# Ternary weight quantisation: the DVE threshold and quantise path, and the ScalarE evacuation of the transposed weights

A Trainium2 kernel in raw Bass, reviewed for correctness before it was run.

## The reference

~~~python
import numpy as np
import jax
import jax.numpy as jnp
def _softmax(x, axis=-1):
    return jax.nn.softmax(x, axis=axis)
def _gelu(x):
    return jax.nn.gelu(x, approximate=True)
def _silu(x):
    return jax.nn.silu(x)
def _sigmoid(x):
    return jax.nn.sigmoid(x)
def _layernorm(x, axis=-1, eps=1e-05):
    m = jnp.mean(x, axis=axis, keepdims=True)
    v = jnp.var(x, axis=axis, keepdims=True)
    return (x - m) / jnp.sqrt(v + eps)
def _scatter_add(tgt, idx, src, axis=0):
    return tgt.at[idx].add(src)
def _segment_sum(src, seg, n):
    return jax.ops.segment_sum(src, seg, n)
kernel_name = 'mk_adaln_ffn_d1_seqx_r4_18b7fc'
def setup_inputs(seed: int=0):
    np.random.seed(seed)
    _w = jnp.asarray
    def _rec_inputs():
        import jax
        import jax.numpy as jnp
        _rk = jax.random.key(seed)
        x = -0.000125 + 0.9999 * jax.random.normal(jax.random.fold_in(_rk, 1), (64, 64, 1024), jnp.float32)
        _lenS = 64 - jax.random.randint(jax.random.fold_in(_rk, 7), (64,), 0, max(1, 64 // 4) + 1, jnp.int32)
        _lenS2 = 64 - jax.random.randint(jax.random.fold_in(_rk, 8), (64,), 0, max(1, 64 // 4) + 1, jnp.int32)
        cond_128 = 0.0061147 + 1.02565 * jax.random.normal(jax.random.fold_in(_rk, 11), (64, 128), jnp.float32)
        return (x, cond_128)
    x, cond_128 = _rec_inputs()
    def _L0_cond_setup():
        import jax, jax.numpy as jnp
        import numpy as np
        K = 8
        T = 1.0
        D_EMBD = 128
        IN_C = 64
        OUT_C = 64
        BS = 32
        H = 1024
        HID = 128
        key = jax.random.key(seed)
        ks = jax.random.split(key, 10)
        s = lambda fan_in: 1.0 / np.sqrt(fan_in)
        return {'x': jax.random.normal(ks[0], (BS, IN_C, H), dtype=jnp.float32), 'embedding': jax.random.normal(ks[1], (BS, D_EMBD), dtype=jnp.float32), 'W0': jax.random.normal(ks[2], (D_EMBD, HID), dtype=jnp.float32) * s(D_EMBD), 'b0': jnp.zeros((HID,), dtype=jnp.float32), 'W1': jax.random.normal(ks[3], (HID, HID), dtype=jnp.float32) * s(HID), 'b1': jnp.zeros((HID,), dtype=jnp.float32), 'W2': jax.random.normal(ks[4], (HID, K), dtype=jnp.float32) * s(HID), 'b2': jnp.zeros((K,), dtype=jnp.float32), 'weight': jax.random.normal(ks[5], (K, OUT_C, IN_C, 1), dtype=jnp.float32) * s(IN_C), 'bias_k': jax.random.normal(ks[6], (K, OUT_C), dtype=jnp.float32) * 0.1}
    _L0_cond_all = _L0_cond_setup()
    _L0_cond_in = {k: v for k, v in _L0_cond_all.items() if k in ('W0', 'b0', 'W1', 'b1', 'W2', 'b2', 'weight', 'bias_k')}
    del _L0_cond_all
    def _L0_ffn_setup():
        import jax, jax.numpy as jnp
        import numpy as np
        EPS = 1e-05
        def _bitlinear(x, w):
            scale = jnp.mean(jnp.abs(w))
            q = jnp.round(jnp.clip(w / (scale + EPS), -1.0, 1.0))
            deq = q * scale
            return x @ deq.T
        key = jax.random.key(seed)
        k1, k2, k3, k4 = jax.random.split(key, 4)
        B, S, H, I = (4, 512, 1024, 2752)
        return {'hidden_states': jax.random.normal(k1, (B, S, H), dtype=jnp.float32), 'w_gate': jax.random.normal(k2, (I, H), dtype=jnp.float32) * 0.02, 'w_up': jax.random.normal(k3, (I, H), dtype=jnp.float32) * 0.02, 'w_down': jax.random.normal(k4, (H, I), dtype=jnp.float32) * 0.02}
    _L0_ffn_all = _L0_ffn_setup()
    _L0_ffn_in = {k: v for k, v in _L0_ffn_all.items() if k in ('w_gate', 'w_up', 'w_down')}
    del _L0_ffn_all
    return {'x': x, 'cond_128': cond_128, 'L0_cond_W0': _L0_cond_in['W0'], 'L0_cond_b0': _L0_cond_in['b0'], 'L0_cond_W1': _L0_cond_in['W1'], 'L0_cond_b1': _L0_cond_in['b1'], 'L0_cond_W2': _L0_cond_in['W2'], 'L0_cond_b2': _L0_cond_in['b2'], 'L0_cond_weight': _L0_cond_in['weight'], 'L0_cond_bias_k': _L0_cond_in['bias_k'], 'L0_ffn_w_gate': _L0_ffn_in['w_gate'], 'L0_ffn_w_up': _L0_ffn_in['w_up'], 'L0_ffn_w_down': _L0_ffn_in['w_down']}
def reference(x, cond_128, L0_cond_W0, L0_cond_b0, L0_cond_W1, L0_cond_b1, L0_cond_W2, L0_cond_b2, L0_cond_weight, L0_cond_bias_k, L0_ffn_w_gate, L0_ffn_w_up, L0_ffn_w_down):
    import jax
    import jax.numpy as jnp
    def _L0_cond_ref(x, embedding, W0, b0, W1, b1, W2, b2, weight, bias_k):
        import jax, jax.numpy as jnp
        import numpy as np
        K = 8
        T = 1.0
        D_EMBD = 128
        IN_C = 64
        OUT_C = 64
        BS = 32
        H = 1024
        HID = 128
        h = jax.nn.gelu(embedding @ W0 + b0, approximate=False)
        h = jax.nn.gelu(h @ W1 + b1, approximate=False)
        att = jax.nn.softmax((h @ W2 + b2) / T, axis=-1)
        agg_w = jnp.einsum('bk,koi->boi', att, weight[..., 0])
        agg_b = att @ bias_k
        out = jnp.einsum('boi,bih->boh', agg_w, x) + agg_b[:, :, None]
        return out
    def _L0_ffn_ref(hidden_states, w_gate, w_up, w_down):
        import jax, jax.numpy as jnp
        import numpy as np
        EPS = 1e-05
        def _bitlinear(x, w):
            scale = jnp.mean(jnp.abs(w))
            q = jnp.round(jnp.clip(w / (scale + EPS), -1.0, 1.0))
            deq = q * scale
            return x @ deq.T
        gate = _bitlinear(hidden_states, w_gate)
        up = _bitlinear(hidden_states, w_up)
        inter = gate * up
        out = _bitlinear(inter, w_down)
        return out
    x = x + _L0_ffn_ref(_L0_cond_ref(x, cond_128, L0_cond_W0, L0_cond_b0, L0_cond_W1, L0_cond_b1, L0_cond_W2, L0_cond_b2, L0_cond_weight, L0_cond_bias_k), L0_ffn_w_gate, L0_ffn_w_up, L0_ffn_w_down)
    return x
_drawn_inputs = setup_inputs
def setup_inputs(seed=0):
    import zlib
    import numpy as np
    out = dict(_drawn_inputs(seed))
    spreads = {'L0_cond_b0': (0.0, 0.8), 'L0_cond_b1': (0.0, 2.0), 'L0_cond_b2': (0.0, 2.0)}
    factors = {'cond_128': 7.162,
     'L0_cond_W0': 6.831,
     'L0_cond_W1': 6.348,
     'L0_cond_W2': 6.016,
     'L0_cond_weight': 2.848,
     'L0_cond_bias_k': 8.0,
     'L0_ffn_w_gate': 2.936,
     'L0_ffn_w_up': 2.809,
     'L0_ffn_w_down': 2.813}
    for name, (base, spread) in spreads.items():
        noise = np.random.default_rng([zlib.crc32(name.encode()), seed]).standard_normal(out[name].shape)
        drawn = base * np.exp(spread * noise) if base else spread * noise
        out[name] = jnp.asarray(drawn.astype(out[name].dtype))
    for name, factor in factors.items():
        out[name] = (out[name] * factor).astype(out[name].dtype)
    return out
~~~

## The kernel before

This version passed the check below.

Parts that the change does not touch are left out, as marked.

~~~python
import concourse.bass as bass
from concourse import mybir
from contextlib import ExitStack
def adaln_ternary_ffn(nc: bass.Bass, x, cond, w0, b0, w1, b1, w2, b2, wk, bias_k, w_gate, w_up, w_down, out):
    f32, bf16, f16, f8, i32 = (mybir.dt.float32, mybir.dt.bfloat16, mybir.dt.float16,
                               mybir.dt.float8e4, mybir.dt.int32)
    ALU, ACT, AX = mybir.AluOpType, mybir.ActivationFunctionType, mybir.AxisListType
    P = 128
    B, C, H = x.shape
    F = w_gate.shape[0]
    NK = wk.shape[0]
    EPS = 1e-5
    TOK = 512
    NT = TOK // P
    NC = B * C // TOK
    BC = TOK // C
    KH = H // P
    FT = F // P
    FR = F - FT * P
    assert FR == 64 and C == 64
    GU = 2 * FT + 1
    UP = FT + 1
    HB = H // TOK
    DN = NT * HB
    OO = P // NK
    OG = C // OO
    CT = 1024
    DP = -(-F // CT)
    L1_LOG = 13
    PROD = 2.0 ** -15
    EXPONENT = 0x7F800000
    NG, ND = FT + 1, KH * DP
    NQ = 2 * NG + ND
    tiles = []
    for w, order in ((w_gate, range(NG)), (w_up, [FT, *range(FT)])):
        for f in order:
            rows = min(P, F - f * P)
            tiles.append((w[f * P:f * P + rows, :], rows, H))
    for r in range(KH):
        for m in range(DP):
            cols = min(CT, F - m * CT)
            tiles.append((w_down[r * P:(r + 1) * P, m * CT:m * CT + cols], P, cols))
    SLOTS = ([("xr", t) for t in range(4)] + [("raw", 0)], [("wd", i) for i in range(5)],
             [("wu", i) for i in range(5)], [("inter", i) for i in range(3, 10)], [("ys", i) for i in range(4)])
    base, wd, wu, it, yy = SLOTS
    loads = []
    loads += [(n, True, True, s) for n, s in enumerate(wd + base + it + wu)]
    loads += [(NG + m, True, False, s) for m, s in zip((19, 20, 21), wd)]
    held = wd[3:] + base + wd[:3] + yy + [("prod", 0)] + it[3:]
    loads += [(NG + m, True, True, s) for m, s in zip([*range(4, 19), *range(4)], held)]
    loads += [(NG + m, False, True, s) for m, s in zip((19, 20, 21), held)]
    HOLD = 9
    loads += [(2 * NG + n, True, False, (base[1:] + wd[:3])[i % 7]) for i, n in enumerate(range(HOLD, ND))]
    last = yy + [base[4], base[3], base[1], base[2], base[0]]
    loads += [(2 * NG + n, True, True, s) for n, s in enumerate(last)]
    loads += [(2 * NG + n, False, True, last[(n - HOLD) % HOLD]) for n in range(HOLD, ND)]
    def hidden(n):
        return n if n < NG else (n - 1) % NG
# ... lines 59 to 61 left out
    SUM_DVE = (0, 1, 7, 10, 17, 20)
# ... lines 63 to 66 left out
    NM = 4
    SCD = 3
    HALF = TOK // 2
    KQ = KH // 2
    NPR = FT // 2
    NS = NPR + 1
    RING = 3
    BLK = KQ * P
    PART = 7 * BLK
    FIRST = 2
    A11, A21, A12, A22, S1, S2, S3, S4 = range(8)
    GRP = NPR // 2
    NCB = 2 * NPR + 1 + NPR
    OPERAND = {"P1": A11, "P6": S2, "P5": S1, "P2": A12, "P7": S3, "P4": A22, "P3": S4}
    SLOT = {"P1": 0, "P2": 1, "P4": 2, "P5": 3, "P6": 4, "P7": 5, "P3": 6}
    QUADS = ("P1", 0), ("P1", 1), ("P5", 0), ("P6", 0), ("P6", 1), ("P5", 1), ("P7", 0), ("P7", 1)
    DOWN = (QUADS + (("P4", 0), ("P4", 1), ("P3", 0), ("P2", 0), ("P2", 1), ("P3", 1)),
            QUADS + (("D", 0), ("D", 1), ("P4", 0), ("P4", 1), ("P3", 0), ("P2", 0), ("P2", 1), ("P3", 1)))
    ND2 = len(DOWN[0]) + len(DOWN[1])
    CHAIN = {"P1": "B", "P6": "B", "P7": "B", "P4": "B", "P2": "B", "P5": "C", "P3": "C", "D": "D"}
    AFTER = {"P6": "P1", "P7": "P6", "P4": "P7", "P2": "P4", "P3": "P5"}
    OUT = {"P1": (0, 0), "P2": (0, 0), "P6": (0, 1), "P3": (0, 1), "P4": (2, 0), "P7": (2, 1), "P5": (2, 1), "D": (2, 1)}
    BLOCK = {"P1": 0, "P6": 1, "P5": 2, "P2": 3, "P7": 4, "P4": 5, "P3": 6}
# ... lines 90 to 118 left out
    with ctx:
        def sb(name, shape, dt):
            return ctx.enter_context(nc.sbuf_tensor(name, shape, dt))
        def sem(name):
            return ctx.enter_context(nc.semaphore(name))
# ... lines 124 to 129 left out
        yp = sb("yp", [P, KH, 2, TOK], f16)
        ys = sb("ys", [P, KH, TOK], f32)
        xa = sb("xa", [P, NT, H], f32)
        xr = sb("xr", [P, NT, H], f32)
        aT = sb("aT", [P, B // 2, C], f32)
        ablk = sb("ablk", [P, NT, P], f32)
        biasb = sb("biasb", [B, C], f32)
        bbc = sb("bbc", [P, TOK], f32)
        prod = sb("prod", [P, 2, TOK], f32)
        g_r = sb("g_r", [P, TOK], f32)
        hi_r = sb("hi_r", [P, TOK], f16)
        ab = sb("ab", [P, 2, TOK], bf16)
        l1 = sb("l1", [P, TOK], bf16)
        p2 = sb("p2", [P, TOK], f32)
        p2b = l1[0:1, :]
        scl = bbc
        raw5 = sb("raw5", [P, CT], f32)
        msk = sb("msk", [P, NM, CT], f8)
        junk = msk[:, :, :].rearrange("p m n -> p (m n)").bitcast(bf16)
        identb = sb("identb", [P, P], bf16)
        onesb = sb("onesb", [P, P], bf16)
        ones = sb("ones", [P, P], f32)
        attT = sb("attT", [NK, B], f32)
        biask = sb("biask", [NK, C], f32)
        wsum = sb("wsum", [P, ND], f32)
        tot = sb("tot", [P, 3], f32)
        mean = sb("mean", [P, 3], f32)
        thr = sb("thr", [P, 3], f32)
        nthr = sb("nthr", [P, 3], f32)
        kk = sb("kk", [P, 3], f32)
        p2t = sb("p2t", [P, NT], f32)
        osc = sb("osc", [P, NT], f32)
        def slot(which, i):
            if which == "xr":
                return xr[:, i, :]
            if which == "raw":
                return raw5[:, :]
            if which == "prod":
                return prod[:, :, :].rearrange("p a n -> p (a n)")
            if which == "inter":
                return inter[:, 2 * i:2 * i + 2, :].rearrange("p a n -> p (a n)")
            if which == "ys":
                return ys[:, 2 * i:2 * i + 2, :].rearrange("p a n -> p (a n)")
            w = {"wu": wuT, "wd": wdT}[which][:, :, :].rearrange("p a n -> p (a n)")
            return w[:, i * 4 * CT:(i + 1) * 4 * CT].bitcast(f32)
        def raw(e):
            n, _, _, s = loads[e]
            return slot(*s)[0:tiles[n][1], 0:tiles[n][2]]
        def part(f, i):
            return inter[:, f, :].bitcast(f16)[:, i * TOK:(i + 1) * TOK]
        def early(n):
            return inter[:, n, :]
        w0_sb, w1_sb = early(0)[:, 0:P], early(0)[:, P:2 * P]
        w2_sb = early(0)[:, 2 * P:2 * P + NK]
        b0_sb, b1_sb = early(0)[:, 272:273], early(0)[:, 273:274]
        b2_sb = early(0)[0:B, 280:280 + NK]
# ... lines 186 to 196 left out
        attd = inter[:, 4:6, :].rearrange("p h (o b) -> p h o b", b=B // 2)
        def agg_copy(copy, h, g, done):
            half = B // 4
            src = ps[g][:, :].rearrange("p (o t e) -> p o t e", o=OO, e=2)
            dst = aT[:, :, :].rearrange("p t (o g) -> p o t g", g=OG)
            for e in range(2):
                copy(dst[e * C:(e + 1) * C, :, h * half:(h + 1) * half, g],
                     src[e * C:(e + 1) * C, :, :, e]).then_inc(done, 1)
        def bias_row(c):
            return biasd[bass.ds(c * BC, BC), :].rearrange("b o -> (b o)").unsqueeze(0).broadcast_to([P, TOK])
# ... lines 207 to 209 left out
        ps = [ctx.enter_context(nc.psum_tensor(f"ps{i}", [P, TOK], f32)) for i in range(8)]
        GUB, DNB, YB = ps[0:4], ps[4:6], ps[6:8]
        PB, PC, PA, WRB = (ps[0], ps[1]), (ps[2], ps[3]), ps[4], ps[5]
        DBANK = ({"B": (ps[5], ps[4]), "C": (ps[0], ps[2])},
                 {"B": (ps[1], ps[4]), "C": (ps[3], ps[5]), "D": (ps[0], ps[2])})
        wcomb = nc.dram_tensor("wcomb", [NS, 2, P, PART // 4], f32).ap()
        dcomb = nc.dram_tensor("dcomb", [NPR, P, PART // 4], f32).ap()
        biasd = nc.dram_tensor("biasd", [B, C], f32).ap()
# ... lines 218 to 245 left out
        PAIRW = PART * 2 // 4
# ... lines 247 to 261 left out
        ps8 = [p[:, :].bitcast(f8) for p in ps]
        def quantised(n):
            rows, cols = tiles[n][1:]
            src, buf = raw(q_load[n]), msk[0:rows, n % NM, :]
            both = cols // (2 * P) * 2 * P
            parts = [(src[:, 0:both].rearrange("p (i c) -> p i c", i=2),
                      buf[:, 0:both].rearrange("p (c i) -> p i c", i=2))]
            if cols > both:
                parts.append((src[:, both:cols], buf[:, both:2 * cols - both].rearrange("p (c i) -> p i c", i=2)[:, 0, :]))
            return parts
        s_cond = sem("s_cond")
        s_cond2 = sem("s_cond2")
        s_cond3 = sem("s_cond3")
        s_ident0 = sem("s_ident0")
        s_ident = sem("s_ident")
        s_pe = sem("s_pe")
        s_cv = sem("s_cv")
        s_ca = sem("s_ca")
        s_agg = sem("s_agg")
        s_aggv = sem("s_aggv")
        s_agg1 = sem("s_agg1")
        slots = sorted({s for _, _, _, s in loads})
        s_raw = {s: sem(f"s_raw_{s[0]}{s[1]}") for s in slots}
        s_sum_act = sem("s_sum_act")
        s_sum_dve = sem("s_sum_dve")
        s_tot = sem("s_tot")
        s_totm = sem("s_totm")
        s_mean = sem("s_mean")
        s_thr = sem("s_thr")
        s_gtv = sem("s_gtv")
        s_q = sem("s_q")
        s_t = sem("s_t")
        s_te = sem("s_te")
        s_x = sem("s_x")
        s_xr = sem("s_xr")
        s_ablk = sem("s_ablk")
        s_bb = sem("s_bb")
        s_bbv = sem("s_bbv")
        s_bst = sem("s_bst")
        s_bias = sem("s_bias")
        s_y = sem("s_y")
        s_yv = sem("s_yv")
        s_abs = sem("s_abs")
        s_l1 = sem("s_l1")
        s_norm = sem("s_norm")
        s_pos = sem("s_pos")
        s_p2 = sem("s_p2")
        s_p2b = sem("s_p2b")
        s_scl = sem("s_scl")
        s_p2T = sem("s_p2T")
        s_p2v = sem("s_p2v")
        s_osc = sem("s_osc")
        s_ysc = sem("s_ysc")
        s_yscp = sem("s_yscp")
        s_yhi = sem("s_yhi")
        s_ylo = sem("s_ylo")
        s_gu = sem("s_gu")
# ... lines 319 to 361 left out
        def _(sp):
# ... lines 363 to 380 left out
            for e, (n, _, _, s) in enumerate(loads):
                if e in small:
                    for dst, src in small[e][1]:
                        sp.dma_start(dst, src).then_inc(small[e][0], 16)
                if e == 4:
                    load_x(0)
# ... lines 387 to 410 left out
            def ring_load(p):
                at = (p % RING) * 2 * PART
                if p < NPR:
                    dst = wg_flat[:, at:at + 2 * PART].bitcast(f32).rearrange("p (h n) -> p h n", h=2)
                    sp.dma_start(dst, wcomb[p].rearrange("h p n -> p h n")).then_inc(s_ring[p % RING], 16)
                else:
                    sp.dma_start(wg_flat[:, at:at + PART].bitcast(f32), wcomb[p, 0]).then_inc(s_ring[p % RING], 16)
# ... lines 418 to 421 left out
            def down_load(g):
                dst = wd_flat[:, 0:GRP * PART].bitcast(f32).rearrange("p (q n) -> p q n", q=GRP)
                sp.dma_start(dst, dcomb[g * GRP:(g + 1) * GRP].rearrange("q p n -> p q n")).then_inc(s_wd, 16)
            def pairs(c):
                for p in range(RING, NS):
                    sp.wait_ge(s_m3, NS * (c - FIRST) + p - RING + 1)
# ... lines 428 to 466 left out
        def _(pool):
# ... lines 468 to 484 left out
            for k in range(SCD, KH):
                nc.gpsimd.tensor_tensor(ys[:, k, :], ys[:, k, :], scl[:, :], ALU.mult).then_inc(s_yscp, 1)
            def chunk(c):
                pool.wait_ge(s_y, KH * c + KH)
# ... lines 489 to 492 left out
            for i in range(NCB):
                pool.wait_ge(s_comb, i + 1)
                dst = wcomb[i // 2, i % 2] if i <= 2 * NPR else dcomb[i - 2 * NPR - 1]
                nc.gpsimd.dma_start(dst, stage(i).bitcast(f32)).then_inc(s_wst[i % 2], 16)
            with pool.Fori(2, NC - 1) as c:
                chunk(c)
        @block.tensor
        def _(pe):
# ... lines 501 to 619 left out
            def product(c, p, what):
# ... lines 621 to 661 left out
                for h in range(2 if p < NPR else 1):
                    out = bank[:, h * HALF:(h + 1) * HALF]
                    for k in range(KQ):
                        w = ring(p, h, BLOCK[what], k)
                        for i in range(2):
                            last = nc.tensor.matmul(out, w, operand(i, OPERAND[what])[:, k, :],
                                                    start=(start and h + k + i == 0), stop=(k == KQ - 1 and i == 1),
                                                    skip_group_check=True)
                last.then_inc(s_done[what], 1)
            def rest(c):
                waited(c)
                for k in range(KH):
                    for i in range(2):
                        last = mm(WRB[:, :].rearrange("p (t n) -> p t n", t=2), wrT[:, k, :], both_halves(i, k),
                                  start=(k + i == 0), stop=(k == KH - 1 and i == 1))
                last.then_inc(s_wr, 1)
            def leftover(bank, t, n, start):
                cols, rows = slice(n * TOK, (n + 1) * TOK), slice(t * P, (t + 1) * P)
# ... lines 680 to 683 left out
            def down_group(c, g, more):
                n, done = NS * (c - FIRST), DN * FIRST + ND2 * (c - FIRST) + g * len(DOWN[0])
                for d, (what, j) in enumerate(DOWN[g]):
# ... lines 687 to 710 left out
                    else:
# ... lines 712 to 721 left out
                        if g and what in ("P2", "P3", "P4"):
                            last = leftover(bank, OUT[what][0] + j, OUT[what][1], False)
                    last.then_inc(s_dn, 1)
                    if more and g and d == 4:
                        norms_T(c + 1)
# ... lines 727 to 740 left out
            for what, n in order0:
# ... lines 742 to 745 left out
                elif what == "G":
                    if n == 0:
                        pe.wait_ge(s_te, 1)
                    else:
                        pe.wait_ge(s_te, n + 1)
                    group(0, n)
                elif what == "U":
                    pe.wait_ge(s_te, NG + n + 1)
                    group(0, FT + n)
            for k in range(KH):
# ... lines 756 to 763 left out
            chunk(1, True)
            def pairs(c, more):
                for p in range(NS):
                    if p == GRP + 1:
# ... lines 768 to 790 left out
        def _(act):
# ... lines 792 to 798 left out
            def hi_y(c, k):
                if isinstance(c, int) and c == 0 and k >= SCD:
                    act.wait_ge(s_yscp, k - SCD + 1)
                else:
                    act.wait_ge(s_ysc, KH * c + k + 1 - (0 if isinstance(c, int) and c == 0 else KH - SCD))
                nc.scalar.copy(yp[:, k, 0, :], ys[:, k, :]).then_inc(s_yhi, 1)
            def residual(c, t):
                act.wait_ge(s_x, 16 * (c + 1))
                if isinstance(c, int) and c == 0:
                    act.wait_ge(s_q, 1 + max(n for n, e in q_load.items() if loads[e][3] == ("xr", t)))
                else:
                    act.wait_ge(s_st[t], 16 * HB * c)
                nc.scalar.copy(xr[:, t, :], xa[:, t, :]).then_inc(s_xr, 1)
            def raw_sum(i):
                e = summed[i]
# ... lines 814 to 822 left out
                nc.scalar.activation(dst[0:rows, 0:tiles[n][2]], raw(e), ACT.Abs,
                                     accum_out=wsum[0:rows, col:col + 1]).then_inc(s_sum_act, 1)
            act.wait_ge(s_pe, 2)
            nc.scalar.activation(h1, ps[1][:, 0:B], ACT.Gelu, bias=b0_sb).then_inc(s_ca, 1)
            act.wait_ge(s_pe, 3)
            nc.scalar.activation(h2, ps[2][:, 0:B], ACT.Gelu, bias=b1_sb).then_inc(s_ca, 1)
            act.wait_ge(s_cv, 3)
            nc.scalar.activation(ex, lg, ACT.Exp, bias=nmx, accum_out=esum).then_inc(s_ca, 1)
            raw_sum(2)
            act.wait_ge(s_bb, 1)
            nc.scalar.copy(biasb[:, :], ps[6][0:B, 0:C]).then_inc(s_bbv, 1)
            raw_sum(3)
            act.wait_ge(s_bbv, 1)
            nc.scalar.dma_start(biasd, biasb[:, :]).then_inc(s_bst, 16)
            act.wait_ge(s_bst, 16)
            nc.scalar.dma_start(bbc[:, :], bias_row(0)).then_inc(s_bias, 16)
            def copy_T(n):
                act.wait_ge(s_t, n + 1)
                bank = ps8[4 + n % 2]
                pairs = bank[:, 0:KH * P].rearrange("p (q f i) -> p i q f", f=P, i=2)
                def blocks(dst):
                    return dst.rearrange("p (i q) f -> p i q f", i=2)
                if n < 2 * NG:
                    f = hidden(n)
                    if f < FT:
                        dst = (wgT, wuT)[n // NG][:, :, f * P:(f + 1) * P]
                    else:
                        dst = wrT[:, :, (n // NG) * FR:(n // NG + 1) * FR]
                    rows = tiles[n][1]
                    nc.scalar.copy(blocks(dst), pairs[:, :, :, 0:rows], saturate=False).then_inc(s_te, 1)
                    return
                r, m = divmod(n - 2 * NG, DP)
                f0, nf = m * (CT // P), min(CT // P, FT - m * (CT // P))
                last = nc.scalar.copy(blocks(wdT[:, f0:f0 + nf // 2 * 2, r * P:(r + 1) * P]),
                                      pairs[:, :, 0:nf // 2, :], saturate=False)
                if f0 + nf == FT:
                    nc.scalar.copy(wdT[:, FT - 1, r * P:(r + 1) * P], pairs[:, 0, nf // 2, :], saturate=False)
                    for h in range(2):
                        last = nc.scalar.copy(wdT[h * FR:(h + 1) * FR, FT, r * P:(r + 1) * P],
                                              pairs[0:FR, 0, nf // 2 + 1, :], saturate=False)
                last.then_inc(s_te, 1)
            for n in (4, 5, 6, 8, 9):
                raw_sum(n)
            for k, n in enumerate((11, 12, 13, 14, 15, 16, 18, 19)):
                magnitudes(0, k)
                raw_sum(n)
            raw_sum(21)
            for g in range(OG):
                act.wait_ge(s_agg, OG + g + 1)
                agg_copy(nc.scalar.copy, 1, g, s_agg1)
            for k in range(KH):
                hi_y(0, k)
            copy_T(0)
            def gate(c, f):
                act.wait_ge(s_gu, GU * c + f + 1)
                if f == 0 and not (isinstance(c, int) and c == 0):
                    act.wait_ge(s_dn, DN * c)
                if isinstance(c, int) and c == 0:
                    for n, e in q_load.items():
                        if loads[e][3] == ("inter", f // 2):
                            act.wait_ge(s_q, n + 1)
                nc.scalar.copy(inter[:, f, :], GUB[f % 4][:, :]).then_inc(s_gv, 1)
            def up(c, u):
                if u == 0:
                    act.wait_ge(s_gu, GU * c + FT + 1)
                    if isinstance(c, int) and c == 0:
                        before = [n for what, n in order0[:order0.index(("U", 0))] if what == "S"]
                        act.wait_ge(s_sum_act, sum(on_act[:max(before) + 1]))
                    nc.scalar.copy(g_r[C:P, :], GUB[FT % 4][0:C, :]).then_inc(s_gr, 1)
                    act.wait_ge(s_uv, UP * c + 1)
                    nc.scalar.copy(hi_r[C:P, :], prod[C:P, 0, :]).then_inc(s_hir, 1)
                    nc.scalar.copy(inter_r[0:C, :], prod[C:P, 0, :]).then_inc(s_uhi, 1)
                else:
                    act.wait_ge(s_uv, UP * c + u + 1)
                    nc.scalar.copy(part(u - 1, 0), prod[:, u % 2, :]).then_inc(s_uhi, 1)
            for what, n in order0:
                if what == "T" and n:
# ... lines 900 to 922 left out
            def hi_quarters(c):
                act.wait_ge(s_ysc, KH * c + SCD)
                for s in range(8):
                    if s >= S1:
                        act.wait_ge(s_sy, 4 * (c - FIRST) + {S1: 1, S2: 3, S3: 3, S4: 4}[s])
                    nc.scalar.copy(operand(0, s), quarter(s)).then_inc(s_yhi, 1)
            chunk(1, True)
            def width(p):
                return TOK if p < NPR else HALF
            def copy_p1(c, p):
                n, w = NS * (c - FIRST) + p, width(p)
                act.wait_ge(s_m1, n + 1)
                if p or not (isinstance(c, int) and c == FIRST):
                    act.wait_ge(s_c11, n)
                nc.scalar.copy(t1[:, 0:w], PB[p % 2][:, 0:w]).then_inc(s_t1, 1)
            def copy_p16(c, p):
                n, w = NS * (c - FIRST) + p, width(p)
                act.wait_ge(s_m6, n + 1)
                if p >= 2:
                    act.wait_ge(s_c12, n - 1)
                nc.scalar.copy(q6[p % 2][:, 0:w], PB[p % 2][:, 0:w]).then_inc(s_q6, 1)
            def copy_p167(c, p):
                n, w = NS * (c - FIRST) + p, width(p)
                act.wait_ge(s_m7, n + 1)
                if p:
                    act.wait_ge(s_c22, n)
                nc.scalar.copy(q67[:, 0:w], PB[p % 2][:, 0:w]).then_inc(s_q67, 1)
            def gate21(c, p):
                act.wait_ge(s_m4, NS * (c - FIRST) + p + 1)
                if p:
                    act.wait_ge(s_i21, NS * (c - FIRST) + p)
                elif not (isinstance(c, int) and c == FIRST):
                    act.wait_ge(s_last, c - FIRST)
                nc.scalar.copy(g21, PB[p % 2][:, 0:HALF]).then_inc(s_g21, 1)
            def hi_blocks(c, p):
                act.wait_ge(s_i12, NPR * (c - FIRST) + p + 1)
                nc.scalar.copy(pair_parts(p, 0, 0, 3), blocks4[p % 2][:, HALF:4 * HALF]).then_inc(s_hiA, 1)
            def hi_sums(c, p):
                act.wait_ge(s_sums, 4 * (NPR * (c - FIRST) + p) + 4)
                nc.scalar.copy(pair_parts(p, 0, 3, 4), sums).then_inc(s_hiS, 1)
            def hi_rest(c):
                act.wait_ge(s_wr, c - FIRST + 1)
                nc.scalar.copy(g_r[C:P, :], WRB[0:C, :]).then_inc(s_gr, 1)
                act.wait_ge(s_uvr, c - FIRST + 1)
                nc.scalar.copy(hi_r[C:P, :], blocks4[0][C:P, TOK:2 * TOK]).then_inc(s_hir, 1)
                nc.scalar.copy(inter_r[0:C, :], blocks4[0][C:P, TOK:2 * TOK]).then_inc(s_uhi, 1)
            def pairs(c, more):
                for p in range(NS):
                    copy_p1(c, p)
# ... lines 972 to 985 left out
                act.wait_ge(s_last, c - FIRST + 1)
                nc.scalar.copy(f_last[0], blocks4[0][:, 0:TOK]).then_inc(s_uhi, 1)
                if more:
                    hi_quarters(c + 1)
# ... lines 990 to 994 left out
        def _(dve):
            V = nc.vector
# ... lines 997 to 1005 left out
            dve.wait_ge(s_pe, 4)
            V.tensor_tensor(lg, ps[3][0:B, 0:NK], b2_sb, ALU.add).then_inc(s_cv, 1)
            dve.wait_ge(s_cv, 2)
            V.tensor_reduce(nmx, lg, AX.X, ALU.max, negate=True).then_inc(s_cv, 1)
            dve.wait_ge(s_ca, 3)
            V.reciprocal(rsum, esum).then_inc(s_cv, 1)
            dve.wait_ge(s_cv, 4)
            V.tensor_scalar(att, ex, rsum, None, ALU.mult).then_inc(s_cv, 1)
            V.tensor_reduce(mask, ident.rearrange("p (k o) -> p o k", o=OO), AX.X, ALU.add).then_inc(s_cv, 1)
            dve.wait_ge(s_cv, 5)
            V.tensor_copy(attr.rearrange("b (k o) -> b k o", o=OO),
# ... lines 1017 to 1022 left out
            for h in range(2):
                V.tensor_tensor(attd[:, h, :, :],
                                attrT[:, h * B // 2:(h + 1) * B // 2].unsqueeze(1).broadcast_to([P, OO, B // 2]),
                                mask.unsqueeze(2).broadcast_to([P, OO, B // 2]), ALU.mult).then_inc(s_cv, 1)
            for g in range(OG):
                dve.wait_ge(s_agg, g + 1)
# ... lines 1029 to 1034 left out
            def conv(c, k):
                dve.wait_ge(s_y, KH * c + k + 1)
                if k == 0:
                    dve.wait_ge(s_bias, 16 * (c + 1))
                    if not (isinstance(c, int) and c == 0):
                        dve.wait_ge(s_yhi, KH * c)
                        dve.wait_ge(s_ylo, KH * c)
                V.tensor_tensor(ys[:, k, :], YB[k % 2][:, :], bbc[:, :], ALU.add).then_inc(s_yv, 1)
                if k >= 1:
                    add_l1(c, k - 1)
                if k == KH - 1:
                    add_l1(c, k)
            def add_l1(c, k):
# ... lines 1048 to 1052 left out
                else:
                    dve.wait_ge(s_l1, KH * c + k)
                    V.tensor_tensor(l1[:, :], l1[:, :], ab[:, k % 2, :], ALU.add).then_inc(s_l1, 1)
            def scales(c):
                dve.wait_ge(s_norm, c + 1)
                V.tensor_scalar(p2[:, :], YB[0][:, :], 2.0 ** -60, None, ALU.max).then_inc(s_pos, 1)
                dve.wait_ge(s_pos, c + 1)
                V.tensor_scalar(p2[:, :].bitcast(i32), p2[:, :].bitcast(i32), EXPONENT, None,
                                ALU.bitwise_and).then_inc(s_p2, 1)
                dve.wait_ge(s_p2, c + 1)
                V.tensor_scalar(scl[:, :].bitcast(i32), p2[:, :].bitcast(i32), -1.0,
                                float((2 * 127 + L1_LOG) << 23), ALU.mult, ALU.add).then_inc(s_scl, 1)
                V.tensor_copy(p2b[:, :], p2[0:1, :]).then_inc(s_p2b, 1)
                dve.wait_ge(s_scl, c + 1)
            def scale_y(c, k):
                V.tensor_tensor(ys[:, k, :], ys[:, k, :], scl[:, :], ALU.mult).then_inc(s_ysc, 1)
            def split_y(c, k):
                dve.wait_ge(s_yhi, KH * c + k + 1)
                V.tensor_tensor(yp[:, k, 1, :], ys[:, k, :], yp[:, k, 0, :], ALU.subtract).then_inc(s_ylo, 1)
            def out_scales(c):
                dve.wait_ge(s_p2T, c + 1)
                V.tensor_copy(p2t[:, :], YB[1][:, 0:NT]).then_inc(s_p2v, 1)
            def out_scales2(c):
                dve.wait_ge(s_p2v, c + 1)
                dve.wait_ge(s_kk, 3)
                V.scalar_tensor_tensor(osc[:, :], p2t[:, :], kk[:, 2:3], p2t[:, :],
                                       ALU.mult, ALU.mult).then_inc(s_osc, 1)
            def partition_sums(m, n):
                i = (NG, 2 * NG, NQ)[m]
                dve.wait_ge(s_sum_act, sum(on_act[:i]))
                dve.wait_ge(s_sum_dve, i - sum(on_act[:i]))
                V.tensor_reduce(tot[:, m:m + 1], wsum[:, 0:n], AX.X, ALU.add).then_inc(s_tot, 1)
            def threshold(m):
                dve.wait_ge(s_totm, m + 1)
                V.tensor_scalar(mean[:, m:m + 1], YB[0][:, 0:1], 1.0 / (F * H), None, ALU.mult).then_inc(s_mean, 1)
                dve.wait_ge(s_mean, m + 1)
                V.tensor_scalar(nthr[:, m:m + 1], mean[:, m:m + 1], EPS, -0.5, ALU.add, ALU.mult)
                V.tensor_scalar(thr[:, m:m + 1], mean[:, m:m + 1], EPS, 0.5, ALU.add, ALU.mult).then_inc(s_thr, 1)
                dve.wait_ge(s_thr, m + 1)
            def quantise(n):
                m, e = min(n // NG, 2), q_load[n]
                rows = tiles[n][1]
                raw_arrived(dve, e)
                if n >= NM:
                    dve.wait_ge(s_t, n - NM + 1)
                for src, dst in quantised(n):
                    last = V.tensor_scalar(dst, src, thr[0:rows, m:m + 1], None, ALU.is_gt, saturate=False)
                last.then_inc(s_gtv, 1)
                dve.wait_ge(s_gtv, n + 1)
                for src, dst in quantised(n):
                    last = V.scalar_tensor_tensor(dst, src, nthr[0:rows, m:m + 1], dst, ALU.is_lt, ALU.subtract,
                                                  saturate=False)
                last.then_inc(s_q, 1)
            def weight_scales():
                V.tensor_scalar(kk[:, 0:1], mean[:, 0:1], -(2.0 ** -(2 * L1_LOG)) / PROD, None, ALU.mult).then_inc(s_kk, 1)
                dve.wait_ge(s_kk, 1)
                V.tensor_tensor(kk[:, 1:2], kk[:, 0:1], mean[:, 1:2], ALU.mult).then_inc(s_kk, 1)
                dve.wait_ge(s_kk, 2)
                V.tensor_tensor(kk[:, 2:3], kk[:, 1:2], mean[:, 2:3], ALU.mult).then_inc(s_kk, 1)
            def product(c, u):
                dve.wait_ge(s_gu, GU * c + FT + u + 1)
                if u >= 2:
                    dve.wait_ge(s_uhi, UP * c + u - 1)
                    dve.wait_ge(s_ulo, UP * c + u - 1)
                elif not (isinstance(c, int) and c == 0):
                    dve.wait_ge(s_uhi, UP * c)
                    dve.wait_ge(s_ulo, UP * c)
                bank = GUB[(FT + u) % 4]
                if u == 0:
                    dve.wait_ge(s_gr, c + 1)
                    V.scalar_tensor_tensor(prod[C:P, 0, :], bank[C:P, :], PROD, g_r[C:P, :],
                                           ALU.mult, ALU.mult).then_inc(s_uv, 1)
                else:
                    dve.wait_ge(s_gv, FT * c + u)
                    V.scalar_tensor_tensor(prod[:, u % 2, :], bank[:, :], PROD, inter[:, u - 1, :],
                                           ALU.mult, ALU.mult).then_inc(s_uv, 1)
            def split(c, u):
                if u == 0:
                    dve.wait_ge(s_hir, c + 1)
                    dve.wait_ge(s_uhi, UP * c + 1)
                    if not (isinstance(c, int) and c == 0):
                        dve.wait_ge(s_dn, DN * c)
                    V.tensor_tensor(inter_r[C:P, :], prod[C:P, 0, :], hi_r[C:P, :], ALU.subtract).then_inc(s_ulo, 1)
                else:
                    dve.wait_ge(s_uhi, UP * c + u + 1)
                    V.tensor_tensor(part(u - 1, 1), prod[:, u % 2, :], part(u - 1, 0),
                                    ALU.subtract).then_inc(s_ulo, 1)
            def output(c, d):
                t, n = d // HB, d % HB
# ... lines 1142 to 1145 left out
                V.scalar_tensor_tensor(xr[:, t, cols], DNB[d % 2][:, :], osc[:, t:t + 1], xr[:, t, cols],
                                       ALU.mult, ALU.add).then_inc(s_o, 1)
            for k in range(KH):
                conv(0, k)
# ... lines 1150 to 1190 left out
            def combine(i):
# ... lines 1192 to 1200 left out
                if i < 2:
                    dve.wait_ge(s_te, NQ)
                else:
                    dve.wait_ge(s_wst[i % 2], 16 * (i // 2))
                V.tensor_tensor(st[:, 2, :, :], b12, b11, ALU.subtract, saturate=False).then_inc(s_cmb, 1)
                V.tensor_tensor(st[:, 4, :, :], b22, b12, ALU.subtract, saturate=False)
                dve.wait_ge(s_cmb, 2 * i + 1)
                V.tensor_tensor(st[:, 1, :, :], b22, st[:, 2, :, :], ALU.subtract, saturate=False).then_inc(s_cmb, 1)
                for b, src in ((0, b11), (3, b21), (6, b22)):
                    V.tensor_copy(st[:, b, :, :].bitcast(f16), src.bitcast(f16))
                dve.wait_ge(s_cmb, 2 * i + 2)
                V.tensor_tensor(st[:, 5, :, :], b21, st[:, 1, :, :], ALU.subtract, saturate=False).then_inc(s_comb, 1)
            def lo_quarter(c, s):
                dve.wait_ge(s_yhi, KH * c + s + 1)
                V.tensor_tensor(operand(1, s), quarter(s), operand(0, s), ALU.subtract).then_inc(s_ylo, 1)
            def sum_quarter(c, s):
                if s == S1:
                    dve.wait_ge(s_ysc, KH * c + SCD)
                    dve.wait_ge(s_ulo, UP * FIRST + 2 * (c - FIRST))
                    V.tensor_tensor(quarter(S1), quarter(A21), quarter(A22), ALU.add).then_inc(s_sy, 1)
                elif s == S3:
                    dve.wait_ge(s_sy, 4 * (c - FIRST) + 1)
                    dve.wait_ge(s_ylo, KH * c + A21 + 1)
                    V.tensor_tensor(quarter(S3), quarter(A11), quarter(A21), ALU.subtract).then_inc(s_sy, 1)
                elif s == S2:
                    dve.wait_ge(s_sy, 4 * (c - FIRST) + 2)
                    V.tensor_tensor(quarter(S2), quarter(S1), quarter(A11), ALU.subtract).then_inc(s_sy, 1)
                else:
                    dve.wait_ge(s_sy, 4 * (c - FIRST) + 3)
                    dve.wait_ge(s_ylo, KH * c + A12 + 1)
                    V.tensor_tensor(quarter(S4), quarter(A12), quarter(S2), ALU.subtract).then_inc(s_sy, 1)
            def outputs(c, more):
                output(c, 0)
# ... lines 1234 to 1288 left out
            def c11(c, p):
# ... lines 1290 to 1296 left out
                elif later(c):
                    dve.wait_ge(s_last, c - FIRST)
                V.tensor_tensor(rr if p < NPR else g21, PA[:, 0:w], t1[:, 0:w], ALU.add).then_inc(s_c11, 1)
            def i11(c, p):
                dve.wait_ge(s_c11, NS * (c - FIRST) + p + 1)
# ... lines 1302 to 1307 left out
                else:
                    dve.wait_ge(s_comb, NCB)
                V.scalar_tensor_tensor(a_block(p, A11), rr[:, u], PROD, rr[:, g], ALU.mult, ALU.mult).then_inc(s_i11, 1)
            def c22(c, p):
                n, w = NS * (c - FIRST) + p, width(p)
# ... lines 1313 to 1448 left out
_INS = ['x', 'cond_128', 'L0_cond_W0', 'L0_cond_b0', 'L0_cond_W1', 'L0_cond_b1', 'L0_cond_W2', 'L0_cond_b2',
        'L0_cond_weight', 'L0_cond_bias_k', 'L0_ffn_w_gate', 'L0_ffn_w_up', 'L0_ffn_w_down']
_OUTS = [((64, 64, 1024), 'float32')]
def kernel(**inputs):
# ... lines 1453 to 1458 left out
    for name in _INS:
        a = _np.ascontiguousarray(inputs[name])
        arrays[f"in_{name}_dram"] = a
        args.append(nc.dram_tensor(f"in_{name}_dram", a.shape, _mybir.dt.from_np(a.dtype), kind="ExternalInput").ap())
    for i, (shape, dtype) in enumerate(_OUTS):
        dt = _mybir.dt.from_np(_np.dtype(dtype))
        args.append(nc.dram_tensor(f"out_{i}_dram", shape, dt, kind="ExternalOutput").ap())
# ... lines 1466 to 1469 left out
~~~

## The change

The change replaces the two comparison passes that made each ternary weight tile with one multiply. Each raw tile is scaled by -2^-9/(mean+eps) and written as fp8e4, whose smallest step is 2^-9, so the cast itself rounds to the nearest integer multiple. The transposed tile is then turned into -1, 0 or +1 by a Sign activation as ScalarE evacuates it from PSUM. This halves VectorE's work per weight tile and drops one semaphore wait per tile.

~~~diff
--- before.py
+++ after.py
@@ -27,8 +27,9 @@
     CT = 1024
     DP = -(-F // CT)
     L1_LOG = 13
     PROD = 2.0 ** -15
+    QUANTUM = 2.0 ** -9
     EXPONENT = 0x7F800000
     NG, ND = FT + 1, KH * DP
     NQ = 2 * NG + ND
     tiles = []
@@ -153,10 +154,10 @@
         biask = sb("biask", [NK, C], f32)
         wsum = sb("wsum", [P, ND], f32)
         tot = sb("tot", [P, 3], f32)
         mean = sb("mean", [P, 3], f32)
-        thr = sb("thr", [P, 3], f32)
-        nthr = sb("nthr", [P, 3], f32)
+        unit = sb("unit", [P, 3], f32)
+        per_unit = sb("per_unit", [P, 3], f32)
         kk = sb("kk", [P, 3], f32)
         p2t = sb("p2t", [P, NT], f32)
         osc = sb("osc", [P, NT], f32)
         def slot(which, i):
@@ -286,10 +287,10 @@
         s_sum_dve = sem("s_sum_dve")
         s_tot = sem("s_tot")
         s_totm = sem("s_totm")
         s_mean = sem("s_mean")
-        s_thr = sem("s_thr")
-        s_gtv = sem("s_gtv")
+        s_unit = sem("s_unit")
+        s_per = sem("s_per")
         s_q = sem("s_q")
         s_t = sem("s_t")
         s_te = sem("s_te")
         s_x = sem("s_x")
@@ -848,19 +849,20 @@
                         dst = (wgT, wuT)[n // NG][:, :, f * P:(f + 1) * P]
                     else:
                         dst = wrT[:, :, (n // NG) * FR:(n // NG + 1) * FR]
                     rows = tiles[n][1]
-                    nc.scalar.copy(blocks(dst), pairs[:, :, :, 0:rows], saturate=False).then_inc(s_te, 1)
+                    nc.scalar.activation(blocks(dst), pairs[:, :, :, 0:rows], ACT.Sign, saturate=False).then_inc(s_te, 1)
                     return
                 r, m = divmod(n - 2 * NG, DP)
                 f0, nf = m * (CT // P), min(CT // P, FT - m * (CT // P))
-                last = nc.scalar.copy(blocks(wdT[:, f0:f0 + nf // 2 * 2, r * P:(r + 1) * P]),
-                                      pairs[:, :, 0:nf // 2, :], saturate=False)
+                last = nc.scalar.activation(blocks(wdT[:, f0:f0 + nf // 2 * 2, r * P:(r + 1) * P]),
+                                            pairs[:, :, 0:nf // 2, :], ACT.Sign, saturate=False)
                 if f0 + nf == FT:
-                    nc.scalar.copy(wdT[:, FT - 1, r * P:(r + 1) * P], pairs[:, 0, nf // 2, :], saturate=False)
+                    nc.scalar.activation(wdT[:, FT - 1, r * P:(r + 1) * P], pairs[:, 0, nf // 2, :], ACT.Sign,
+                                         saturate=False)
                     for h in range(2):
-                        last = nc.scalar.copy(wdT[h * FR:(h + 1) * FR, FT, r * P:(r + 1) * P],
-                                              pairs[0:FR, 0, nf // 2 + 1, :], saturate=False)
+                        last = nc.scalar.activation(wdT[h * FR:(h + 1) * FR, FT, r * P:(r + 1) * P],
+                                                    pairs[0:FR, 0, nf // 2 + 1, :], ACT.Sign, saturate=False)
                 last.then_inc(s_te, 1)
             for n in (4, 5, 6, 8, 9):
                 raw_sum(n)
             for k, n in enumerate((11, 12, 13, 14, 15, 16, 18, 19)):
@@ -1085,24 +1087,20 @@
             def threshold(m):
                 dve.wait_ge(s_totm, m + 1)
                 V.tensor_scalar(mean[:, m:m + 1], YB[0][:, 0:1], 1.0 / (F * H), None, ALU.mult).then_inc(s_mean, 1)
                 dve.wait_ge(s_mean, m + 1)
-                V.tensor_scalar(nthr[:, m:m + 1], mean[:, m:m + 1], EPS, -0.5, ALU.add, ALU.mult)
-                V.tensor_scalar(thr[:, m:m + 1], mean[:, m:m + 1], EPS, 0.5, ALU.add, ALU.mult).then_inc(s_thr, 1)
-                dve.wait_ge(s_thr, m + 1)
+                V.tensor_scalar(unit[:, m:m + 1], mean[:, m:m + 1], EPS, -1.0 / QUANTUM, ALU.add, ALU.mult).then_inc(s_unit, 1)
+                dve.wait_ge(s_unit, m + 1)
+                V.reciprocal(per_unit[:, m:m + 1], unit[:, m:m + 1]).then_inc(s_per, 1)
+                dve.wait_ge(s_per, m + 1)
             def quantise(n):
                 m, e = min(n // NG, 2), q_load[n]
                 rows = tiles[n][1]
                 raw_arrived(dve, e)
                 if n >= NM:
                     dve.wait_ge(s_t, n - NM + 1)
                 for src, dst in quantised(n):
-                    last = V.tensor_scalar(dst, src, thr[0:rows, m:m + 1], None, ALU.is_gt, saturate=False)
-                last.then_inc(s_gtv, 1)
-                dve.wait_ge(s_gtv, n + 1)
-                for src, dst in quantised(n):
-                    last = V.scalar_tensor_tensor(dst, src, nthr[0:rows, m:m + 1], dst, ALU.is_lt, ALU.subtract,
-                                                  saturate=False)
+                    last = V.tensor_scalar(dst, src, per_unit[0:rows, m:m + 1], None, ALU.mult, saturate=False)
                 last.then_inc(s_q, 1)
             def weight_scales():
                 V.tensor_scalar(kk[:, 0:1], mean[:, 0:1], -(2.0 ** -(2 * L1_LOG)) / PROD, None, ALU.mult).then_inc(s_kk, 1)
                 dve.wait_ge(s_kk, 1)
~~~

## The check

The check is the build for the chip, then a run in the instruction-level simulator with its race detector on. The run must end, and the outputs must be finite and agree with the reference within bounds. The ways it can end:

A. it passes
B. a data race: two accesses to the same memory (SBUF, PSUM or DRAM) that nothing orders, a PSUM bank conflict among them
C. a semaphore race: a wait that different increments can meet, or an increment or clear that is not ordered with a wait and can change what the wait sees
D. deadlock or hang: instructions wait on each other for ever, whether the build finds the cycle, the simulator stops, or the run times out
E. NaN or inf turns up in an output or on the way
F. wrong values: finite, but they differ from the reference by more than the check allows
G. a read of memory that was never written or still holds another tile's data, or an access out of bounds
H. the build refuses the kernel: no space, an operand or instruction that the hardware rules do not allow, or a check of the builder such as low-precision accumulation
I. the chip stops the program with an error

## The review, before the run

**Numerics of the new quantiser (highest risk).**
- `unit = (mean + EPS) * (-1.0 / QUANTUM)` is -512(mean+eps). `per_unit` is its reciprocal, so `dst` receives -(w/(mean+eps))·2^-9.
- With bias 7 and three mantissa bits, fp8e4 has subnormals k·2^-9 for k = 1..7. A ratio up to 0.5 is at most 2^-10, and the tie goes to even, hence to zero, as in `jnp.round`. Anything above 0.5 becomes at least 2^-9.
- The weights are normal, so mean is about 0.8σ. The largest ratio is near 6.6, or code 7, far from overflow. The reference's clip to ±1 is reproduced by Sign.
- Reciprocal and multiply rounding can move only weights within about 1e-7 of the cut. That is around one weight in 8.4 million, comparable to the old thresholds.

**Sign convention.** The old result `(w < nthr) - (w > thr)` was the negated ternary value. The new one is negated too, through the minus in `-1.0 / QUANTUM`. `kk[:, 0:1]` keeps its minus for three negated factors.

**Transpose in between.**
- `quantised` interleaves two halves as byte pairs, and `pairs` unpacks them with `i=2`. The PE therefore appears to move 2-byte elements.
- New bytes are 0x00–0x07 and 0x80–0x87. As bf16 or fp16 patterns none is NaN or inf.
- Some pairs are 16-bit subnormals such as 0x0001. The old bytes 0x00 and 0x38 also made a subnormal, 0x0038, and about 31 % of weights are zero. A flush there would already have broken the previous version.
- A lost sign on -0.0 is harmless, since Sign sees zero either way.
- In the 704-column tile, `both` is 512. The last 192 columns use only `i=0`, and stale odd bytes are finite codes that are never evacuated.

**Every evacuation uses Sign.** `copy_T` has one branch for gate/up and three copies for down: the even blocks, block `FT - 1`, and the two `FR` halves. All four are converted. PE waits `s_te` at `n + 1` and `NG + n + 1`, and `combine` waits `NQ` (68). That fits `copy_T` being the only producer, one increment per tile. Downstream combinations therefore still see only -1, 0 and 1.

**Semaphores.**
- `s_unit` and `s_per` each rise once per `threshold(m)`, and the waits are `m + 1` for m = 0, 1, 2.
- The wait on `s_unit` orders the read of `unit`. The wait on `s_per` orders `per_unit` before its use as a pointer scalar. The Trainium skill's VectorE page says DVE program order does not make such a read safe, so both waits are needed and present.
- Removing `s_gtv` is sound, because the second pass that reread `dst` is gone. `s_q` still rises once per tile on the last part.
- The two-part tile relies on in-order DVE completion, exactly as the old second pass did.

**Buffers.**
- `msk[n % 4]` is rewritten only after `dve.wait_ge(s_t, n - NM + 1)`, so the transpose of tile n-4 has finished.
- PE reading and raw-slot reuse remain tied to `s_q`. `quantise` now reads the raw tile once, by the instruction or pair that precedes that increment.
- The `junk` alias of `msk` gains no new writer. Initial gate sums are covered by `partition_sums` before quantisation starts.
- The PSUM banks and the order of their accesses are unchanged.

**Build.**
- Two [P, 3] tensors and two semaphores replace the same number.
- `activation` with a positional function and default bias is already used for Abs, including 64-row tiles. Access patterns match those of the old `copy`.
- New combinations are the `saturate=False` keyword on `activation` and a default bias with fp8 PSUM input.
- Sign joins existing table functions and stays far from the set limits.

**Least trusted place.** The cast to fp8 subnormals in `V.tensor_scalar(dst, src, per_unit[0:rows, m:m + 1], ...)` together with `ACT.Sign` returning 0 at zero. If the simulator flushed fp8 subnormals or gave Sign(0) = 1, the values would be wrong everywhere. Round-to-nearest-even with subnormals and Sign(0) = 0 are the ordinary semantics.

Chances: A 0.86, B 0.02, C 0.01, D 0.01, E 0.01, F 0.05, G 0.01, H 0.03, I 0.00.

Forecast: A.

## The result

The version failed with a data race.

~~~text
RaceCondition: Single-core race (core 0)
WRITE(prod) without proper synchronization with prior op READ(prod) which is DVE instruction #115, but this WRITE is only synchronized with DVE instructions through #114.
Prior Instruction I-10506 : DVE TensorScalarPtr wait:S[s_t]>=37 out=[dt.float8e4@msk_set:[[4096, 128], [1, 2], [2, 512]]] in=[dt.float32@prod_set:[[1024, 128], [1, 1024]], dt.float32@per_unit_set+1:[[3, 128], [1, 1]]] op0=AluOpType.mult reverse0=False op1=AluOpType.bypass reverse1=False apply_transpose=False is_tensor_scalar_addr=False is_scalar_tensor_tensor=False is_tensor_tensor_scan=False negate_second_output=False  update:S[s_q]++1
Current Instruction I-10522 : DVE TensorScalarPtr wait:S[s_gr]>=1 out=[dt.float32@prod_set+65536:[[1024, 64], [1, 512]]] in=[dt.float32@ps1_set+32768:[[512, 64], [1, 512]], 0.000030517578125, dt.float32@g_r_set+32768:[[512, 64], [1, 512]]] op0=AluOpType.mult reverse0=False op1=AluOpType.mult reverse1=False apply_transpose=False is_tensor_scalar_addr=False is_scalar_tensor_tensor=True is_tensor_tensor_scan=False negate_second_output=False  update:S[s_uv]++1
~~~

## The repair

A later version passed the same check. Against the failing version:

~~~diff
--- before.py
+++ after.py
@@ -1111,18 +1111,20 @@
                 dve.wait_ge(s_gu, GU * c + FT + u + 1)
                 if u >= 2:
                     dve.wait_ge(s_uhi, UP * c + u - 1)
                     dve.wait_ge(s_ulo, UP * c + u - 1)
                 elif not (isinstance(c, int) and c == 0):
                     dve.wait_ge(s_uhi, UP * c)
                     dve.wait_ge(s_ulo, UP * c)
                 bank = GUB[(FT + u) % 4]
                 if u == 0:
+                    if isinstance(c, int) and c == 0:
+                        dve.wait_ge(s_q, 1 + max(n for n, e in q_load.items() if loads[e][3] == ("prod", 0)))
                     dve.wait_ge(s_gr, c + 1)
                     V.scalar_tensor_tensor(prod[C:P, 0, :], bank[C:P, :], PROD, g_r[C:P, :],
                                            ALU.mult, ALU.mult).then_inc(s_uv, 1)
                 else:
                     dve.wait_ge(s_gv, FT * c + u)
                     V.scalar_tensor_tensor(prod[:, u % 2, :], bank[:, :], PROD, inter[:, u - 1, :],
                                            ALU.mult, ALU.mult).then_inc(s_uv, 1)
             def split(c, u):
                 if u == 0:
~~~

## Why

**The two accesses.** The `prod` buffer has two uses in the printed code. `slot` returns it as a raw-tile slot: `if which == "prod": return prod[:, :, :].rearrange("p a n -> p (a n)")`. `product` writes it as the FFN product buffer.

In `held`, the entry `("prod", 0)` comes after 2 + 5 + 3 + 4 = 14 others, so it pairs with m = 18, the fifteenth value of `[*range(4, 19), *range(4)]`. The tile is NG + 18 = 22 + 18 = 40.

The message agrees. The prior instruction waits for `s_t` >= 37, which is `n - NM + 1` for n = 40. It writes `msk` at offset 0 (40 % 4 = 0) and uses column 1 of `per_unit` (40 // 22 = 1). It reads all 1024 columns of `prod` on 128 partitions.

The current instruction is `product(0, 0)`, which writes `prod[C:P, 0, :]`, partitions 64 to 127 and columns 0 to 511. The two overlap.

**What ordered them before.** Each old `quantise(n)` ended its first pass with `last.then_inc(s_gtv, 1)` and then ran `dve.wait_ge(s_gtv, n + 1)`. That wait ordered tile n's two passes. It also made VectorE wait once per tile on its own recent work.

In `quantise(41)`, the wait for 42 is met by tile 41's first pass. That pass comes after both of tile 40's reads of `prod`. The earlier version passed, which fits at least one such wait standing before `product(0, 0)`.

**What is left afterwards.** The change deletes `s_gtv` along with the second pass. A quantise now waits only for its raw tile and for `s_t` >= n - 3, which speaks of tiles up to n - 4.

`product(0, 0)` waits for `s_gu` >= 22 and `s_gr` >= 1. No visible wait on that path asks for `s_q` >= 41. The first up group's own `s_te` wait asks only for 23. The visible `s_q` waits in `gate` cover the `inter` slots, whose highest tile is NG + 3 = 25.

So VectorE reaches the write with proof of its own instructions only through #114. The read is #115.

**The repair.** All of it is the guarded wait `dve.wait_ge(s_q, 1 + max(...))`, placed before the first write. Only tile 40 uses slot `("prod", 0)`, so the value is 41. `s_q` rises once per tile in VectorE order, so 41 means that tile 40's read has completed.

The wait cannot block for ever, because the quantise it waits for is earlier in the same queue. It adds a real completion dependency, so it cures the ordering rather than hiding it. `residual` already uses the same expression for the `xr` slots.

The guard limits the wait to chunk 0, after which no raw tile is loaded into `prod`. The write of `prod[:, 1, :]` at u = 1 comes after the wait and is covered too.

**What has nothing to do with it.** The fp8 multiply, the reciprocal, `s_unit`, `s_per` and the `Sign` evacuations are unchanged by the repair. The repaired version passed the same check, so the new numerics meet the bounds.

**Not settled.** The body of `order0` and VectorE's order through it are left out, so the wait that supplies #114 is not shown. An `s_t` wait of 40 from `quantise(43)` would prove tiles through 39 and would fit. Restoring a per-tile wait on VectorE's own semaphore might also clear the message; not run.

## On a chip

Probably only the checker objects. The VectorE page of the Trainium skill gives a model in which an instruction whose output starts in another quadrant than the last output into the same memory starts only when all earlier Vector instructions have finished. Tile 40's output starts at partition 0 and the product's at partition 64, so this instruction or one between them would be held; the page calls this a model, its measured stale accesses are reads after writes, and no chip run is shown.

## The review in hindsight

The review forecast A and gave a data race 0.02. The step that failed is "Removing `s_gtv` is sound, because the second pass that reread `dst` is gone." It assumed that the wait served only the two passes of one tile, and it did not ask which later VectorE writes leaned on it.

The next section adds "PE reading and raw-slot reuse remain tied to `s_q`". That was not checked slot by slot. For `xr` and `inter` it holds: `residual` and `gate` carry explicit `s_q` waits. For `("prod", 0)` the next writer is `product`, and its visible waits at `u == 0` are `s_gu`, `s_gr`, and for later chunks `s_uhi` and `s_ulo`. None is `s_q`.

The `slot` function, the `held` list and the body of `product` are all printed. Counting `held` gives tile 40, and following `prod` shows a reader and a writer on one engine with no visible direct wait. The omitted order could have hidden another wait, but the missing one deserved the place of least trust.

The numerical part held up, since the repaired version passes with the same quantiser.

## What to carry to other kernels

When a change removes a semaphore wait, list every later access that the wait ordered, not only the pair it appears to serve. On an engine whose compute instructions complete in order, a wait on its own semaphore also covers those before the one that raised it, including reads of buffers that are written much later. For each buffer with a second use as a staging slot, find the first writer of the next use and the wait that covers the last reader; if sibling slots have an explicit wait and one does not, find out what orders that one, since it may lean on something incidental.
